# A change to a kernel

A Trainium2 kernel in raw Bass. Each change is traced through the code before it is run; then its result is given, and at the end why.

## The inputs

From the reference program:

~~~python
kernel_name = 'mk_adj_preln_d4_adj_r2_604ab9'
~~~

The reference program's inputs, by name, type and shape:

~~~text
x: float32 [4096, 128]
adj: float32 [4096, 4096]
L0_gnn_W: float32 [128, 128]
L0_gnn_b: float32 [128]
L0_gnn_gamma: float32 [128]
L0_gnn_beta: float32 [128]
L1_gnn_W: float32 [128, 128]
L1_gnn_b: float32 [128]
L2_gnn_W: float32 [128, 128]
L2_gnn_B: float32 [128]
L2_gnn_mu: float32 [1]
L2_gnn_sigma: float32 [1]
L3_gnn_weight: float32 [128, 128]
L3_gnn_bias: float32 [128]
~~~

## The kernel

This version passes the check below. Parts that the changes do not touch are left out, as marked.

~~~python
import concourse.bass as bass
from concourse import mybir
from contextlib import ExitStack
P = 128
N = 4096
PANEL = 512
NP = N // PANEL
B = PANEL // P
NBLK = N // P
TILE_SLOTS = 9
S_SLOTS = 3
KEEP_AT, USE_AT = (0, 2, 3, 5), (-8, -6, -5, -4)
ONES_AHEAD = 2
KEPT_LOAD_AHEAD = 9
Y_SLOTS = 2
MAIN_BANKS, CHAIN_BANKS, SMALL_BANKS = 3, 2, 3
ROW_SUMS_BANK = ("main", 1)
IN, L0, L1A, L1B, L2, L3 = "input", 0, 1, 2, 3, 4
LN_EPS = 1e-5
BN_EPS = 1e-5
DEG_EPS = 1e-6
TINY = 1e-18
CUTOFF = 0.5
LAST_ROW_AFTER = (L0, 0, 4)
X_PAIR_BEHIND_VISIT = {NP - 1: 1, 2 * NP - 1: 2, 4 * NP - 1: 3}
FIRST_ROW = ("norm 0 norm 1", "scale 0 transpose 0", "scale 1 support 0", "transpose 1 support 1", "", "", "", "")
INPUT_ORDERS = {0: ("norm",), 4: ("scale", "transpose"), 5: ("support",)}
LN_SLOTS = 8
KEPT = ("x..x..x.",
        "x...x...",
        "xxx.x...",
        "xxx..x..",
        ".x.x.xx.",
        "xx...xxx",
        "x..xx..x",
        "x..x...x")
HOLD = 7
def kept_in_dram(i, j):
    return KEPT[i][j] == "x"
def early_layer0(i, j):
    return j == i + 1 and i < 3
STAGES = {
    IN: [(0, "norm"), (0, "scale"), (0, "transpose"), (0, "support")],
    "batch_norm": [(0, "bn_apply"), (2, "untranspose"), (2, "norm"), (3, "scale")],
    L1A: [(2, "dense")],
    L1B: [(1, "dense"), (2, "norm"), (4, "transpose"), (6, "support")],
    L2: [(1, "untranspose"), (2, "norm")],
    L3: [(2, "dense")],
}
MAKES = {("batch_norm", "scale"): (L1A, 2), (L1A, "dense"): (L1B, 2),
         (L1B, "support"): (L2, 2), (L2, "norm"): (L3, 1)}
def sweeps():
    up = range(NP)
    fresh_last = lambda i, rest: [*range(i - 1), *rest, *range(max(i - 1, 0), i)]
    rows = [(i, j, False, j <= i or early_layer0(i, j)) for i in up
            for j in ([0] if i == 1 else []) + fresh_last(i, range(NP - 1, i, -1))[:7 if i != 1 else 6] + [i]]
    l0 = [(i, j, True, False) for i in up for j in range(i + 1, NP) if not early_layer0(i, j)]
    l1a = [(i, j, True, False) for j in up for i in (0, 1)] + [(1, 0, False, True)]
    l1a += [(i, j, True, j < i) for i in range(2, NP) for j in fresh_last(i, range(i, NP))]
    turn = [(1, 1), (2, 2), (0, 0), (1, 0), (2, 1), (2, 0)]
    turn += [(i, j) for i in range(3, NP) for j in fresh_last(i, [i])]
# ... lines 62 to 65 left out
class Step:
    def __init__(self, kind, layer=None, i=0, j=0, visit=None, k=None, e=None, bank=None, bank_uses=0, bank_free=None,
                 first=False, last=False, operand=None, products=0, ready=None, stages=None,
                 norm=None, ev=None, ev_free=0, rows=None, rows_free=0, ht=None, ht_free=0, ht_e=None,
                 support=None, diag_free=0, chain_count=0, main_count=0, n=None):
        self.kind, self.layer = kind, layer
        self.i, self.j, self.visit = i, j, visit
        self.k = k
        self.e, self.bank, self.bank_uses = e, bank, bank_uses
        self.bank_free = bank_free
        self.first, self.last = first, last
        self.operand, self.ready = operand, ready
        self.products, self.stages = products, stages
# ... lines 79 to 86 left out
class Planner:
    def __init__(self):
        self.steps, self.visits = [], []
        self.tick = 0
        self.count = dict.fromkeys(["product", "main", "chain", "small", "norm", "first_norms", "result", "biased"], 0)
        self.readers = {"ev": [], "rows": [], "ht": []}
        self.open = []
        self.late = []
        self.made_by, self.due, self.made = {}, {}, {}
        self.silu_norms = []
        self.row_adds, self.row_visit = 0, None
        self.groups, self.bank_user = {}, {}
        self.size = {}
    def emit(self, kind, **fields):
        self.steps.append(Step(kind, **fields))
        return self.steps[-1]
    def small(self, kind, **fields):
        e = self.count["small"]
        self.count["small"] += 1
        return self.emit(kind, e=e, bank=e % SMALL_BANKS, bank_uses=e // SMALL_BANKS, **fields)
    def take(self, buffer):
        readers = self.readers[buffer]
        readers.append(None)
        n = len(readers) - 1
        return {buffer: n, buffer + "_free": readers[n - 2] + 1 if n >= 2 else 0}
    def stage(self, panel):
        _, what = panel.stages.pop(0)
        layer, i = panel.layer, panel.i
        if what == "dense":
# ... lines 116 to 122 left out
            if layer == L1B:
                panel.biased = s.biased
                panel.silu = s.silu = len(self.silu_norms)
                s.silu_free = self.silu_norms[s.silu - 2] + 1 if s.silu >= 2 else 0
                self.silu_norms.append(None)
            if layer == L3:
# ... lines 129 to 137 left out
        elif what == "norm":
            s = self.emit("norm", layer=layer, i=i, norm=self.count["norm"], rows=None, e=None)
            self.count["norm"] += 1
            if layer == L1B:
                half = self.take("rows")
                panel.rows, s.rows, s.rows_free = half["rows"], half["rows"], half["rows_free"]
            if layer in ("batch_norm", L2):
                s.e = panel.e
# ... lines 146 to 150 left out
        elif what == "scale":
# ... lines 152 to 154 left out
            if layer == IN:
                half = self.take("rows")
                panel.rows, s.rows, s.rows_free = half["rows"], half["rows"], half["rows_free"]
            made_by = ("norm", panel.norm)
        elif what == "transpose":
# ... lines 160 to 172 left out
    def begin(self, layer, i, start, **fields):
        panel = Step("panel", layer=layer, i=i, stages=[(start + d, w) for d, w in STAGES[layer]], **fields)
        self.open.append(panel)
        return panel
    def first_sweep(self, rows):
        inputs = [Step("panel", layer=IN, i=i, stages=list(STAGES[IN])) for i in range(NP)]
        visit_of = {}
        def run(orders):
            words = orders.split()
            while words:
                what, i = words.pop(0), int(words.pop(0))
                if what == "product":
                    j = int(words.pop(0))
                    self.product(visit_of[i, j], L0, i, j, "chain")
                elif what == "degree_row":
                    self.made["degree_row", i] = self.small("degree_row", i=i).e
                else:
                    assert inputs[i].stages[0][1] == what, (what, i)
                    self.stage(inputs[i])
        for i in range(NP):
            if i == 0:
                orders = FIRST_ROW
            else:
                todo = [f"product {i} 0", f"product {i - 1} {i - 1}"][::1 if i > 1 else -1]
                todo += [f"product {i - 2} {i - 1}"] if i >= 2 and early_layer0(i - 2, i - 1) else []
                todo += [f"product {i} {j}" for j in range(1, i)]
                todo.insert(3, f"degree_row {i - 1}")
                orders, given = [], 0
                for n in range(NP):
                    upto = -(-(n + 1) * len(todo) // NP) if n < NP - 1 else len(todo)
                    upto = upto if n >= NP - 2 else min(upto, len(todo) - 1)
                    inputs_now = [f"{what} {i + 1}" for what in INPUT_ORDERS.get(n, ()) if i + 1 < NP]
                    orders.append(" ".join(todo[given:upto] + inputs_now))
# ... lines 206 to 222 left out
    def run_due(self):
        for panel in self.open:
            while panel.stages and panel.stages[0][0] <= self.tick:
                self.stage(panel)
        self.open = [p for p in self.open if p.stages]
        ready = [t for t in self.late if self.due.get((t[1], t[3]), 1 << 30) <= self.tick]
        kept = [t for t in self.late if t[0] <= len(self.visits) - (HOLD)]
        if kept or ready:
            for t in ready + [t for t in kept if t not in ready]:
                self.late.remove(t)
                self.product(*t, "chain")
            self.run_due()
    def take_until(self, made, what):
        while what not in made:
            self.stage(next(panel for panel in self.open if panel.stages))
    def need(self, layer, j):
        self.take_until(self.made_by, (layer, j))
# ... lines 240 to 252 left out
        last = g.products == self.size[key]
# ... lines 254 to 279 left out
    def radial_steps(self):
# ... lines 281 to 284 left out
        seeds, masks, freed, before = [], [], [], 0
# ... lines 286 to 288 left out
        def place(k, order, step):
            at.setdefault(k, []).append((order, step))
        for n, s in enumerate(keeps + uses):
# ... lines 292 to 295 left out
            if keep or not kept_in_dram(s.i, s.j):
# ... lines 297 to 306 left out
                counts["cleared"] += s.i == s.j
                ready = ("masked", counts["masked"], counts["cleared"] if s.i == s.j else 0)
                for kind, k, order in (("radial_seed", seed, n), ("radial_newton", newton, n + 0.1),
                                       ("radial_exp", exp, n + 1.4), ("radial_mask", mask, n + 1.5)):
# ... lines 311 to 313 left out
                if keep:
                    slot_stores[slot] += 1
                    step = Step("radial_store", **fields)
                    step.ready = ready
                    place(mask + 1, n + 1.7, step)
                    stored[s.i, s.j] = (slot, slot_stores[slot])
                    freed.append((mask + 1, ("stored", slot, slot_stores[slot])))
            else:
                slot_loads[slot] += 1
                before = max(before, s.k - KEPT_LOAD_AHEAD)
                step = Step("radial_load", **fields)
                step.free, step.stored = free[1], stored[s.i, s.j]
                place(before, n, step)
                ready = ("loaded", slot, slot_loads[slot])
            if not keep:
                s.n, s.ready = n, ready
                freed.append((s.k, ("used", s.k + 1)))
        for n, s in enumerate(s for s in products if s.layer == L3 and s.i == s.j):
            s.ones = n + 1
            place(s.k - ONES_AHEAD, -1, Step("add_ones", visit=s.visit, i=s.i, j=s.j))
# ... lines 334 to 340 left out
    def tile_loads(self):
        first, last = {}, {}
        for v in self.visits:
            v.k = v.radial = v.added = 0
        for t, s in enumerate(self.steps):
            uses_tile = s.kind in ("row_add", "radial_seed", "radial_newton", "radial_mask", "add_ones") or s.kind == "product" and s.layer != L2
            if not uses_tile:
                continue
            v = self.visits[s.visit]
            if s.kind == "product":
                v.k = s.k + 1
            elif s.kind == "row_add":
                v.added = s.adds + (s.n == 0)
                if s.n == 1:
                    last[s.before] = max(last[s.before], t)
            elif s.kind == "radial_mask":
                v.radial = s.ready[1]
            first.setdefault(s.visit, t)
            last[s.visit] = t
        loads, at = {}, -1
        in_slot, turns = [None] * (TILE_SLOTS + 1), [0] * (TILE_SLOTS + 1)
        for v, visit in enumerate(self.visits):
            if v not in first:
                continue
            slots = range(TILE_SLOTS + (v < self.layer0_visits))
            slot = min(slots, key=lambda n: -1 if in_slot[n] is None else last[in_slot[n]])
            visit.slot, visit.before = slot, in_slot[slot]
            turns[slot] += 1
            visit.turn = turns[slot]
            if visit.before is not None:
                at = max(at, last[visit.before])
                assert at < first[v], ("a tile is kept too long", v)
            in_slot[slot] = v
            loads.setdefault(at, []).append(v)
        steps = [Step("load", visit=v) for v in loads.get(-1, [])]
# ... lines 376 to 379 left out
    def run(self):
# ... lines 381 to 385 left out
        for n, (main, chain, tiles) in enumerate(all_sweeps):
# ... lines 387 to 391 left out
            if main == L1A:
                self.made["bias3"] = self.small("batch_norm").e
                for i in range(NP):
                    self.begin("batch_norm", i, self.tick + i)
                while (L1A, 0) not in self.made_by:
                    self.run_due()
                    self.tick += 1
            self.run_due()
            for i, j, m, ch in tiles:
# ... lines 401 to 409 left out
                if ch:
                    if self.due.get((chain, j), 1 << 30) <= self.tick:
                        self.product(v, chain, i, j, "chain")
                    else:
                        self.late.append((v, chain, i, j))
                self.run_due()
# ... lines 416 to 421 left out
def graph_layers_kernel(nc, x_in, adj_in, w0, b0, gamma, beta, w1, b1, w2, b2, mu, sigma, w3, b3, out):
    fp32, bf16 = mybir.dt.float32, mybir.dt.bfloat16
    ACT = mybir.ActivationFunctionType
    ALU = mybir.AluOpType
    steps, visits = Planner().run()
    with ExitStack() as ctx:
        def sb(name, shape):
            return ctx.enter_context(nc.sbuf_tensor(name, shape, fp32))
        def sem(name):
            return ctx.enter_context(nc.semaphore(name))
        kept = nc.dram_tensor("kept_weights", [NP, NP, P, B, PANEL], fp32, kind="Internal").ap()
# ... lines 433 to 450 left out
        bias3_in = sb("bias3_in", [1, P])
        col_vec = sb("col_vec", [P, 2])
        radial_in = sb("radial_in", [1, 2])
        radial = sb("radial", [P, 5])
        ident = sb("ident", [P, P])
        ones = sb("ones", [P, P])
        bias3 = sb("bias3", [P, P])
        tiny = sb("tiny", [P, 1])
        minus_half = sb("minus_half", [P, NBLK])
        row_sum = sb("row_sum", [P, NBLK])
        deg_in = sb("deg_in", [P, NBLK])
        d0 = sb("d0", [P, NBLK])
        deg3_in = sb("deg3_in", [P, 2, NBLK])
        d3 = sb("d3", [P, NBLK])
        ln_stats = sb("ln_stats", [P, B, 6])
        ln_mv = sb("ln_mv", [P, B, 2])
        ln_var = sb("ln_var", [P, LN_SLOTS, B])
        ln_negmean = sb("ln_negmean", [P, LN_SLOTS, B])
        ln_rstd = sb("ln_rstd", [P, LN_SLOTS, B])
        ln_scale = sb("ln_scale", [P, B])
        ln_shift = sb("ln_shift", [P, LN_SLOTS, B])
        bn_stats = sb("bn_stats", [P, NP, 6])
        bn_mv = sb("bn_mv", [P, 2])
        bn_var = sb("bn_var", [P, 1])
        bn_rstd = sb("bn_rstd", [P, 1])
        bn_affine = sb("bn_affine", [P, 3])
        def psum(name):
            return ctx.enter_context(nc.psum_tensor(name, [P, PANEL], fp32))
        banks = {("main", b): psum(f"main_{b}") for b in range(MAIN_BANKS)}
        banks.update({("chain", b): psum(f"chain_{b}") for b in range(CHAIN_BANKS)})
        small = [psum(f"small_{b}") for b in range(SMALL_BANKS)]
        row_sums = banks[ROW_SUMS_BANK][:, 0:NBLK]
        def by_block(ap):
            return ap.rearrange("p (b n) -> p b n", b=B)
        tile_loaded = [sem(f"tile_loaded_{s}") for s in range(TILE_SLOTS + 1)]
        x_loaded = [sem(f"x_loaded_{n}") for n in range(NP // 2)]
        first_consts_loaded = sem("first_consts_loaded")
        consts_loaded = sem("consts_loaded")
        zeroed = sem("zeroed")
        consts_made = sem("consts_made")
        ones_added = sem("ones_added")
        support0_biased = sem("support0_biased")
        activated = sem("activated")
        products_done = sem("products_done")
        small_done = sem("small_done")
        small_taken = [sem(f"small_taken_{b}") for b in range(SMALL_BANKS)]
        main_taken = sem("main_taken")
        chain_taken = sem("chain_taken")
        rows_added = sem("rows_added")
        folds_done = sem("folds_done")
        sums_read = sem("sums_read")
        blocks_added = sem("blocks_added")
        layer0_out = sem("layer0_out")
        bn_applied = sem("bn_applied")
        normed = sem("normed")
        variance_ready = sem("variance_ready")
        rstd_ready = sem("rstd_ready")
        shift_ready = sem("shift_ready")
        degree_ready = sem("degree_ready")
        operand0_ready = sem("operand0_ready")
        diag_ready = sem("diag_ready")
        degree3_in_ready = sem("degree3_in_ready")
        degree3_raw = sem("degree3_raw")
        bn_variance_ready = sem("bn_variance_ready")
        bn_rstd_ready = sem("bn_rstd_ready")
        bn_affine_ready = sem("bn_affine_ready")
        radial_ready = sem("radial_ready")
        recip_seeded = sem("recip_seeded")
        recip_done = sem("recip_done")
        exp_done = sem("exp_done")
        weights_masked = sem("weights_masked")
        diagonal_cleared = sem("diagonal_cleared")
        weights_stored = [sem(f"weights_stored_{s}") for s in range(S_SLOTS)]
# ... lines 524 to 527 left out
        def on_all(v):
            return v.rearrange("(a n) -> a n", a=1).broadcast_to([P, P])
# ... lines 530 to 535 left out
        CONSTS_LOADED = 16 * len(consts)
        CONSTS_MADE = 4
        def wait_loaded(engine, v):
            engine.wait_ge(tile_loaded[visits[v].slot], 16 * visits[v].turn)
        def tile_of(v):
            slot = visits[v].slot
            return tiles[:, slot, :, :] if slot < TILE_SLOTS else weights[:, S_SLOTS - 1, :, :]
        def wait_taken(engine, e):
            engine.wait_ge(small_taken[e % SMALL_BANKS], e // SMALL_BANKS + 1)
        def wait_slot_free(engine, free):
            if free is None:
                return
            if free[0] == "stored":
                engine.wait_ge(weights_stored[free[1]], 16 * free[2])
            else:
                engine.wait_ge(products_done, free[1])
        def wait_weights(engine, ready):
            if ready[0] == "loaded":
                engine.wait_ge(weights_loaded[ready[1]], 16 * ready[2])
            else:
                engine.wait_ge(weights_masked, ready[1])
                if ready[2]:
                    engine.wait_ge(diagonal_cleared, ready[2])
        block = ctx.enter_context(nc.Block())
        @block.sync
        def _(sp):
            def load_x(pair):
                pair_blocks = slice(2 * B * pair, 2 * B * pair + 2 * B)
                sp.dma_start(x[:, pair_blocks, :], x_in[:, pair_blocks, :]).then_inc(x_loaded[pair], 16)
            load_x(0)
            for s in steps:
                if s.kind == "load":
                    v = visits[s.visit]
                    if v.before is not None:
                        old = visits[v.before]
                        if old.k:
                            sp.wait_ge(products_done, old.k)
                        if old.added:
                            sp.wait_ge(rows_added, old.added)
                        if old.radial:
                            sp.wait_ge(weights_masked, old.radial)
                    sp.dma_start(tile_of(s.visit), adj_in[v.i, v.j, :, :, :]).then_inc(tile_loaded[v.slot], 16)
                    if s.visit in X_PAIR_BEHIND_VISIT:
                        load_x(X_PAIR_BEHIND_VISIT[s.visit])
                elif s.kind == "radial_load":
                    sp.wait_ge(weights_stored[s.stored[0]], 16 * s.stored[1])
                    wait_slot_free(sp, s.free)
                    sp.dma_start(weights[:, s.n % S_SLOTS, :, :], kept[s.i, s.j, :, :, :])\
                        .then_inc(weights_loaded[s.n % S_SLOTS], 16)
        @block.gpsimd
        def _(pool):
            nc.gpsimd.memset(ident[:, :], 0.0).then_inc(zeroed, 1)
            nc.gpsimd.memset(ones[:, :], 1.0).then_inc(consts_made, 1)
            nc.gpsimd.memset(tiny[:, :], TINY).then_inc(consts_made, 1)
            nc.gpsimd.memset(minus_half[:, :], -0.5).then_inc(consts_made, 1)
            pool.wait_ge(zeroed, 1)
            nc.gpsimd.affine_select(out=ident[:, :], in_=ident[:, :], compare_op=ALU.not_equal, fill=1.0, base=0,
                                    pattern=[[-1, P]], channel_multiplier=1).then_inc(consts_made, 1)
            pool.wait_ge(consts_made, CONSTS_MADE)
            pool.wait_ge(first_consts_loaded, 32)
            for s in steps:
                if s.kind == "support" and s.layer == IN:
                    wait_taken(pool, s.e)
                    support = support0[:, B * s.i:B * s.i + B, :]
                    nc.gpsimd.tensor_tensor(support, support, bias_rows[:, 2, :].unsqueeze(1).broadcast_to([P, B, P]), ALU.add)\
                        .then_inc(support0_biased, 1)
                elif s.kind == "norm":
                    h = s.norm % LN_SLOTS
                    pool.wait_ge(variance_ready, s.norm + 1)
                    nc.gpsimd.tensor_tensor(ln_rstd[:, h, :], ln_var[:, h, :], minus_half[:, 0:B], ALU.pow)\
                        .then_inc(rstd_ready, 1)
                    if s.layer in (IN, "batch_norm"):
                        pool.wait_ge(rstd_ready, s.norm + 1)
                        nc.gpsimd.tensor_tensor(ln_shift[:, h, :], ln_negmean[:, h, :], ln_rstd[:, h, :], ALU.mult)\
                            .then_inc(shift_ready, 1)
                elif s.kind == "degrees":
                    blocks = slice(B * s.i, B * s.i + B)
                    pool.wait_ge(sums_read, s.i + 1)
                    nc.gpsimd.tensor_tensor(d0[:, blocks], deg_in[:, blocks], minus_half[:, 0:B], ALU.pow)\
# ... lines 615 to 619 left out
                elif s.kind == "batch_norm":
                    pool.wait_ge(bn_variance_ready, 1)
                    nc.gpsimd.tensor_tensor(bn_rstd[:, :], bn_var[:, :], minus_half[:, 0:1], ALU.pow)\
                        .then_inc(bn_rstd_ready, 1)
                elif s.kind == "radial_mask" and s.i == s.j:
                    pool.wait_ge(weights_masked, s.ready[1])
                    w = weights[:, s.n % S_SLOTS, :, :]
# ... lines 627 to 630 left out
        def _(act):
            order = [0]
            def then(ins):
                order[0] += 1
                ins.then_inc(act_order, 1)
                act.wait_ge(act_order, order[0])
# ... lines 637 to 642 left out
            for s in steps:
                if s.kind in ("transpose", "degree_row") or s.kind == "support" and s.layer == IN:
                    act.wait_ge(small_done, s.e + 1)
                blocks = slice(B * s.i, B * s.i + B)
                if s.kind == "chain_evacuate":
                    act.wait_ge(products_done, s.k + 1)
# ... lines 649 to 652 left out
                elif s.kind == "transpose":
                    if s.ht_free:
                        act.wait_ge(small_done, s.ht_free)
                    nc.scalar.activation(rows_t[:, s.ht % 2, :], small[s.bank][:, :], ACT.Copy)\
                        .then_inc(small_taken[s.bank], 1)
                elif s.kind == "support" and s.layer == IN:
                    nc.scalar.activation(support0[:, blocks, :], by_block(small[s.bank][:, :]), ACT.Copy)\
                        .then_inc(small_taken[s.bank], 1)
# ... lines 661 to 678 left out
                elif s.kind == "scale":
                    h = s.norm % LN_SLOTS
                    act.wait_ge(shift_ready, s.first_norms + 1)
                    if s.layer == IN and s.rows_free:
                        act.wait_ge(small_done, s.rows_free)
                    for b in range(B):
                        to = rows[:, s.rows % 2, b, :] if s.layer == IN else operand_of[L1A][:, B * s.i + b, :]
                        last = nc.scalar.activation(to, x[:, B * s.i + b, :], ACT.Relu, scale=ln_rstd[:, h, b:b + 1],
                                                    bias=ln_shift[:, h, b:b + 1])
                    last.then_inc(normed, 1)
                elif s.kind == "bn_apply":
# ... lines 690 to 692 left out
                    nc.scalar.activation(sums_t[:, s.ev % 2, :], partial[:, s.i, :], ACT.Relu,
                                         scale=bn_affine[:, 0:1], bias=bn_affine[:, 2:3]).then_inc(bn_applied, 1)
                elif s.kind == "dense" and s.layer == L1A:
                    silu_table = True
                    wait_taken(act, s.e)
                    to = operand_of[L1B][:, blocks, :]
                    nc.scalar.activation(to, to, ACT.Silu).then_inc(activated, 1)
                elif s.kind == "dense" and s.layer == L1B:
                    silu_table = True
                    wait_taken(act, s.e)
                    to = silu[:, s.silu % 2, :, :]
                    nc.scalar.activation(to, to, ACT.Silu).then_inc(activated, 1)
                elif s.kind == "dense" and s.layer == L3:
                    wait_taken(act, s.e)
                    act.dma_start(out[PANEL * s.i:PANEL * s.i + PANEL, :].rearrange("(b p) f -> p b f", p=P),
                                  scratch[:, s.result % 2, :, :]).then_inc(stored[s.result % 2], 16)
                elif s.kind == "radial_seed":
# ... lines 710 to 715 left out
                    if silu_table:
                        nc.scalar.preload_act_table_set("natural_log_exp_and_others")
                        silu_table = False
                    then(nc.scalar.activation(y, tile_of(s.visit), ACT.Ln, bias=tiny[:, 0:1]))
                    nc.scalar.activation(y, y, ACT.Exp, scale=-1.0).then_inc(recip_seeded, 1)
                elif s.kind == "radial_exp":
# ... lines 722 to 725 left out
                    act.wait_ge(recip_done, s.m + 1)
                    then(nc.scalar.activation(y, y, ACT.Square, bias=radial[:, 2:3]))
                    nc.scalar.activation(y, y, ACT.Exp, scale=radial[:, 4:5]).then_inc(exp_done, 1)
                elif s.kind == "radial_store":
# ... lines 730 to 735 left out
        def _(dve):
            order = [0]
            def then(ins):
                order[0] += 1
                ins.then_inc(dve_order, 1)
                dve.wait_ge(dve_order, order[0])
            def over_blocks(ap):
                return ap.unsqueeze(2).broadcast_to([P, B, P])
            def layer_norm(s, to):
                h = s.norm % LN_SLOTS
                xs = x[:, B * s.i:B * s.i + B, :]
                for b in range(B):
                    last = nc.vector.bn_stats(ln_stats[:, b, :], xs[:, b, :])
                then(last)
                for b in range(B):
                    last = nc.vector.bn_aggr(ln_mv[:, b, :], ln_stats[:, b, :])
                then(last)
                if s.layer in (IN, "batch_norm"):
                    if s.norm >= LN_SLOTS:
                        dve.wait_ge(normed, s.norm - LN_SLOTS + 1)
                    then(nc.vector.tensor_scalar(ln_negmean[:, h, :], ln_mv[:, :, 0], -1.0, None, ALU.mult))
                    nc.vector.tensor_scalar(ln_var[:, h, :], ln_mv[:, :, 1], LN_EPS, None, ALU.add)\
                        .then_inc(variance_ready, 1)
                    return
                nc.vector.tensor_scalar(ln_var[:, h, :], ln_mv[:, :, 1], LN_EPS, None, ALU.add)\
                    .then_inc(variance_ready, 1)
                then(nc.vector.tensor_tensor(scratch[:, s.norm % 2, :, :], xs, over_blocks(ln_mv[:, :, 0]), ALU.subtract))
                dve.wait_ge(rstd_ready, s.norm + 1)
                scale = ln_rstd[:, h, :]
                if s.layer == L2:
                    then(nc.vector.tensor_tensor(ln_scale[:, :], scale, d3[:, B * s.i:B * s.i + B], ALU.mult))
                    scale = ln_scale[:, :]
                nc.vector.scalar_tensor_tensor(out=to, in0=scratch[:, s.norm % 2, :, :], scalar=0.0, in1=over_blocks(scale),
                                               op0=ALU.max, op1=ALU.mult).then_inc(normed, 1)
            def add_bias(to, s, n):
                dve.wait_ge(small_done, s.e + 1)
                return nc.vector.tensor_tensor(to, by_block(small[s.bank][:, :]),
                                               bias_rows[:, n, :].unsqueeze(1).broadcast_to([P, B, P]), ALU.add)
            dve.wait_ge(consts_made, CONSTS_MADE)
            for s in steps:
                blocks = slice(B * s.i, B * s.i + B)
                if s.kind == "row_add":
                    acc = row_acc[:, s.i % 2, :, :]
                    wait_loaded(dve, s.visit)
                    tile = tile_of(s.visit)
                    if s.n == 1:
                        if s.i >= 2:
                            dve.wait_ge(folds_done, s.i - 1)
                        nc.vector.tensor_tensor(acc, tile_of(s.before), tile, ALU.add).then_inc(rows_added, 1)
                    elif s.n:
                        dve.wait_ge(rows_added, s.adds - 1)
                        nc.vector.tensor_tensor(acc, acc, tile, ALU.add).then_inc(rows_added, 1)
                    if s.last:
                        dve.wait_ge(rows_added, s.adds)
                        then(nc.vector.tensor_tensor(acc[:, 0:2, :], acc[:, 0:2, :], acc[:, 2:4, :], ALU.add))
                        nc.vector.tensor_tensor(acc[:, 0, :], acc[:, 0, :], acc[:, 1, :], ALU.add)\
                            .then_inc(blocks_added, 1)
                elif s.kind == "layer3_degrees":
                    dve.wait_ge(sums_read, NP)
                    then(nc.vector.tensor_scalar(deg3_in[:, 0, :], row_sum[:, :], 1.0, None, ALU.add))
                    then(nc.vector.tensor_scalar(deg3_in[:, 1, :], deg3_in[:, 0, :], 0.0, None, ALU.is_gt))
                    nc.vector.tensor_scalar(deg3_in[:, 0, :], deg3_in[:, 0, :], 1e-30, None, ALU.max)\
                        .then_inc(degree3_in_ready, 1)
                    dve.wait_ge(degree3_raw, 1)
                    then(nc.vector.tensor_tensor(d3[:, :], d3[:, :], deg3_in[:, 1, :], ALU.mult))
                    dve.wait_ge(consts_loaded, CONSTS_LOADED)
                elif s.kind == "layer0_evacuate":
                    part = partial[:, s.i, :]
                    dve.wait_ge(chain_taken, s.chain_count)
                    if s.k is not None:
                        dve.wait_ge(products_done, s.k + 1)
                        nc.vector.tensor_tensor(part, banks[s.bank][:, :], part, ALU.add)\
                            .then_inc(main_taken, 1)
                        dve.wait_ge(main_taken, s.i + 1)
                    wait_taken(dve, s.e)
                    then(nc.vector.tensor_tensor(part, part, degree_rows[:, s.i, :], ALU.mult))
                    nc.vector.bn_stats(bn_stats[:, s.i, :], part).then_inc(layer0_out, 1)
                elif s.kind == "batch_norm":
                    dve.wait_ge(layer0_out, NP)
                    then(nc.vector.bn_aggr(bn_mv[:, :], bn_stats[:, :, :].rearrange("p n s -> p (n s)")))
                    nc.vector.tensor_scalar(bn_var[:, :], bn_mv[:, 1:2], BN_EPS, None, ALU.add)\
                        .then_inc(bn_variance_ready, 1)
                    dve.wait_ge(bn_rstd_ready, 1)
                    dve.wait_ge(consts_loaded, CONSTS_LOADED)
                    then(nc.vector.tensor_tensor(bn_affine[:, 0:1], bn_rstd[:, :], col_vec[:, 0:1], ALU.mult))
                    then(nc.vector.tensor_tensor(bn_affine[:, 1:2], bn_mv[:, 0:1], bn_affine[:, 0:1], ALU.mult))
                    nc.vector.tensor_tensor(bn_affine[:, 2:3], col_vec[:, 1:2], bn_affine[:, 1:2], ALU.subtract)\
                        .then_inc(bn_affine_ready, 1)
                    dve.wait_ge(small_done, s.e + 1)
                    then(nc.vector.tensor_copy(radial[:, 0:2], small[s.bank][:, P:P + 2]))
                    then(nc.vector.reciprocal(radial[:, 2:3], radial[:, 0:1]))
                    then(nc.vector.tensor_scalar(radial[:, 3:4], radial[:, 1:2], radial[:, 1:2], -2.0, ALU.mult, ALU.mult))
                    nc.vector.reciprocal(radial[:, 4:5], radial[:, 3:4]).then_inc(radial_ready, 1)
                    nc.vector.tensor_copy(bias3[:, :], small[s.bank][:, 0:P]).then_inc(small_taken[s.bank], 1)
                elif s.kind == "main_evacuate":
# ... lines 831 to 834 left out
                    if s.chain_count:
                        dve.wait_ge(chain_taken, s.chain_count)
                        nc.vector.tensor_tensor(to, banks[s.bank][:, :], partial[:, s.i, :], ALU.add)\
                            .then_inc(main_taken, 1)
                    else:
                        nc.vector.tensor_copy(to, banks[s.bank][:, :]).then_inc(main_taken, 1)
                elif s.kind == "norm":
                    xs = x[:, blocks, :]
                    if s.layer == IN and s.i % 2 == 0:
                        dve.wait_ge(x_loaded[s.i // 2], 16)
                    if s.e is not None:
                        dve.wait_ge(small_done, s.e + 1)
                        nc.vector.tensor_tensor(xs, xs, by_block(small[s.e % SMALL_BANKS][:, :]), ALU.add)\
                            .then_inc(small_taken[s.e % SMALL_BANKS], 1)
                        wait_taken(dve, s.e)
                    if s.layer == L1B:
                        dve.wait_ge(activated, s.biased + 1)
                        then(nc.vector.tensor_tensor(xs, xs, silu[:, s.silu % 2, :, :], ALU.add))
                    if s.layer == L1B:
                        if s.rows_free:
                            dve.wait_ge(small_done, s.rows_free)
                        layer_norm(s, rows[:, s.rows % 2, :, :])
                    elif s.layer == L2:
                        layer_norm(s, operand_of[L3][:, blocks, :])
                    else:
                        layer_norm(s, None)
                elif s.kind == "dense" and s.layer == L1A:
                    add_bias(operand_of[L1B][:, blocks, :], s, 0).then_inc(small_taken[s.bank], 1)
                elif s.kind == "dense" and s.layer == L1B:
                    if s.silu_free:
                        dve.wait_ge(normed, s.silu_free)
                    add_bias(silu[:, s.silu % 2, :, :], s, 0).then_inc(small_taken[s.bank], 1)
                elif s.kind == "support" and s.layer != IN:
                    add_bias(operand_of[L2][:, blocks, :], s, 1).then_inc(small_taken[s.bank], 1)
                elif s.kind == "dense" and s.layer == L3:
                    xs = x[:, blocks, :]
                    if s.result == 0:
                        wait_taken(dve, s.bias3)
                    then(nc.vector.tensor_tensor(xs, xs, bias3[:, :].unsqueeze(1).broadcast_to([P, B, P]), ALU.add))
                    dve.wait_ge(small_done, s.e + 1)
                    if s.result >= 2:
                        dve.wait_ge(stored[s.result % 2], 16 * (s.result // 2))
                    for b in range(B):
                        n = B * s.i + b
                        last = nc.vector.scalar_tensor_tensor(
                            out=scratch[:, s.result % 2, b, :], in0=small[s.bank][:, b * P:b * P + P],
                            scalar=d3[:, n:n + 1], in1=x[:, n, :], op0=ALU.mult, op1=ALU.add)
                    last.then_inc(small_taken[s.bank], 1)
                elif s.kind == "add_ones":
                    wait_loaded(dve, s.visit)
                    for b in range(B):
                        on_diagonal = tile_of(s.visit)[:, b, b * P:b * P + P]
                        nc.vector.tensor_tensor(on_diagonal, on_diagonal, ident[:, :], ALU.add).then_inc(ones_added, 1)
                elif s.kind == "radial_newton":
                    y = recips[:, s.m % Y_SLOTS, :, :]
                    t = weights[:, s.n % S_SLOTS, :, :]
                    dve.wait_ge(recip_seeded, s.m + 1)
                    wait_slot_free(dve, s.free)
                    then(nc.vector.tensor_tensor(t, tile_of(s.visit), y, ALU.mult))
                    flat = lambda a: a.rearrange("p b n -> p (b n)")
                    nc.vector.scalar_tensor_tensor(out=flat(y), in0=flat(t), scalar=2.0, in1=flat(y),
                                                   op0=ALU.subtract, op1=ALU.mult).then_inc(recip_done, 1)
                elif s.kind == "radial_mask":
                    dve.wait_ge(exp_done, s.m + 1)
                    nc.vector.scalar_tensor_tensor(
                        out=weights[:, s.n % S_SLOTS, :, :], in0=tile_of(s.visit), scalar=CUTOFF,
                        in1=recips[:, s.m % Y_SLOTS, :, :], op0=ALU.is_lt, op1=ALU.mult).then_inc(weights_masked, 1)
        @block.tensor
        def _(pe):
            def wait_operand(made_by):
                what, n = made_by
                if what == "small":
                    wait_taken(pe, n)
                elif what == "activated":
                    pe.wait_ge(activated, n + 1)
                elif what == "norm":
                    pe.wait_ge(normed, n + 1)
            def wait_sums(ready):
                what, n = ready
                if what == "main":
                    pe.wait_ge(main_taken, n + 1)
                else:
                    pe.wait_ge(bn_applied, n)
            pe.wait_ge(consts_made, CONSTS_MADE)
            pe.wait_ge(first_consts_loaded, 32)
            for s in steps:
                if s.bank_uses:
                    pe.wait_ge(small_taken[s.bank], s.bank_uses)
                if s.kind == "product":
                    if s.layer == L2:
                        wait_weights(pe, s.ready)
                        moving = weights[:, s.n % S_SLOTS, :, :]
                    else:
                        wait_loaded(pe, s.visit)
                        moving = tile_of(s.visit)
                    if s.layer == L3 and s.i == s.j:
                        pe.wait_ge(ones_added, B * s.ones)
                    wait_operand(s.operand)
                    group, evacuations = s.bank_free
                    if s.first and s.bank == ROW_SUMS_BANK:
                        pe.wait_ge(sums_read, NP)
                    if s.first and evacuations:
                        pe.wait_ge(main_taken if group == "main" else chain_taken, evacuations)
                    bank = banks[s.bank]
                    for b in range(B):
                        if s.layer == L0:
                            pe.wait_ge(operand0_ready, B * s.operand[1] + b + 1)
                        last = nc.tensor.matmul(bank[:, :], operand_of[s.layer][:, B * s.j + b, :], moving[:, b, :],
                                                start=s.first and b == 0, stop=s.last and b == B - 1)
                    last.then_inc(products_done, 1)
                elif s.kind == "dense":
                    wait_sums(s.ready)
                    for b in range(B):
                        last = nc.tensor.matmul(small[s.bank][:, b * P:b * P + P],
                                                sums_t[:, s.ev % 2, b * P:b * P + P],
                                                w_sb[:, 3 if s.layer == L3 else 1, :], start=True, stop=True)
                    last.then_inc(small_done, 1)
                elif s.kind == "untranspose":
                    wait_sums(s.ready)
                    for b in range(B):
                        last = nc.tensor.transpose(small[s.bank][:, b * P:b * P + P],
                                                   sums_t[:, s.ev % 2, b * P:b * P + P], ident[:, :])
                    last.then_inc(small_done, 1)
                elif s.kind == "transpose":
                    pe.wait_ge(normed, s.norm + 1)
                    for b in range(B):
                        last = nc.tensor.transpose(small[s.bank][:, b * P:b * P + P], rows[:, s.rows % 2, b, :],
                                                   ident[:, :])
                    last.then_inc(small_done, 1)
                elif s.kind == "support":
                    w = 0 if s.layer == IN else 2
                    wait_taken(pe, s.ht_e)
                    for b in range(B):
                        last = nc.tensor.matmul(small[s.bank][:, b * P:b * P + P],
# ... lines 969 to 971 left out
                elif s.kind == "fold":
                    pe.wait_ge(blocks_added, s.i + 1)
                    for b in range(B):
                        last = nc.tensor.matmul(row_sums[:, B * s.i + b:B * s.i + b + 1],
# ... lines 976 to 978 left out
                elif s.kind == "degree_row":
                    pe.wait_ge(diag_ready, s.i + 1)
                    nc.tensor.matmul(small[s.bank][:, :], ones[:, :], diag[:, s.i % 2, :, :].rearrange("p b n -> p (b n)"),
                                     start=True, stop=True).then_inc(small_done, 1)
                elif s.kind == "batch_norm":
                    pe.wait_ge(consts_loaded, CONSTS_LOADED)
                    nc.tensor.matmul(small[s.bank][:, 0:P], ones[0:1, :], bias3_in[:, :], start=True, stop=True)
                    nc.tensor.matmul(small[s.bank][:, P:P + 2], ones[0:1, :], radial_in[0:1, :],
                                     start=True, stop=True).then_inc(small_done, 1)
_INS = ["x", "adj", "L0_gnn_W", "L0_gnn_b", "L0_gnn_gamma", "L0_gnn_beta", "L1_gnn_W", "L1_gnn_b", "L2_gnn_W",
        "L2_gnn_B", "L2_gnn_mu", "L2_gnn_sigma", "L3_gnn_weight", "L3_gnn_bias"]
_OUTS = [((4096, 128), "float32")]
def kernel(**inputs):
# ... lines 992 to 997 left out
    for name in _INS:
# ... lines 999 to 1004 left out
        args.append(nc.dram_tensor(f"in_{name}_dram", a.shape, _mybir.dt.from_np(a.dtype), kind="ExternalInput").ap())
    for i, (shape, dtype) in enumerate(_OUTS):
        dt = _mybir.dt.from_np(_np.dtype(dtype))
        args.append(nc.dram_tensor(f"out_{i}_dram", shape, dt, kind="ExternalOutput").ap())
# ... lines 1009 to 1013 left out
~~~

## The check

Each version is built for the chip and then run in the instruction-level simulator with its race detector on. The run must end, and the outputs must be finite and agree with the reference within bounds. A version can fail by a data race, a semaphore race, a deadlock, NaN or inf, wrong values, a read of memory that it has not written, or a refusal by the build. The simulator fills memory that was never written with NaN and refuses most reads of bytes that still belong to an earlier tile. The race detector takes semaphore waits and drains, with what follows from them, as order. Queue order serves between TensorE's matmuls and transposes, except in the row-tile case below; on another engine it does not order a compute instruction's write after an earlier compute instruction's read, whatever the distance. It also counts as data races, when nothing orders them, two engines on one PSUM bank and 32-partition quadrant, reads included; two matmuls from different row tiles of one tiling mode into one bank and quadrant; and two Pool instructions in which different Q7 cores both read or both write the same 16 partitions, the cores being counted from each operand's start partition. A wait on an engine's compute instruction covers its earlier compute instructions. Most reads of SBUF or PSUM bytes last written under another tensor's name are refused, padding included.

## Change 1, to the kernel above

~~~diff
--- before.py
+++ after.py
@@ -22,6 +22,7 @@
 TINY = 1e-18
 CUTOFF = 0.5
 LAST_ROW_AFTER = (L0, 0, 4)
+HALVED_VISITS = (NP - 1, 2 * NP - 1, 3 * NP - 1)
 X_PAIR_BEHIND_VISIT = {NP - 1: 1, 2 * NP - 1: 2, 4 * NP - 1: 3}
 FIRST_ROW = ("norm 0 norm 1", "scale 0 transpose 0", "scale 1 support 0", "transpose 1 support 1", "", "", "", "")
 INPUT_ORDERS = {0: ("norm",), 4: ("scale", "transpose"), 5: ("support",)}
@@ -484,6 +485,7 @@
             return ap.rearrange("p (b n) -> p b n", b=B)
         tile_loaded = [sem(f"tile_loaded_{s}") for s in range(TILE_SLOTS + 1)]
         x_loaded = [sem(f"x_loaded_{n}") for n in range(NP // 2)]
+        second_half_loaded = sem("second_half_loaded")
         first_consts_loaded = sem("first_consts_loaded")
         consts_loaded = sem("consts_loaded")
         zeroed = sem("zeroed")
@@ -574,7 +576,12 @@
                             sp.wait_ge(rows_added, old.added)
                         if old.radial:
                             sp.wait_ge(weights_masked, old.radial)
-                    sp.dma_start(tile_of(s.visit), adj_in[v.i, v.j, :, :, :]).then_inc(tile_loaded[v.slot], 16)
+                    if s.visit in HALVED_VISITS:
+                        halves = [(slice(0, 2), tile_loaded[v.slot]), (slice(2, 4), second_half_loaded)]
+                    else:
+                        halves = [(slice(0, 4), tile_loaded[v.slot])]
+                    for part, loaded in halves:
+                        sp.dma_start(tile_of(s.visit)[:, part, :], adj_in[v.i, v.j, :, part, :]).then_inc(loaded, 16)
                     if s.visit in X_PAIR_BEHIND_VISIT:
                         load_x(X_PAIR_BEHIND_VISIT[s.visit])
                 elif s.kind == "radial_load":
@@ -782,14 +789,22 @@
                         if s.i >= 2:
                             dve.wait_ge(folds_done, s.i - 1)
                         nc.vector.tensor_tensor(acc, tile_of(s.before), tile, ALU.add).then_inc(rows_added, 1)
-                    elif s.n:
+                    elif s.n and not s.last:
                         dve.wait_ge(rows_added, s.adds - 1)
                         nc.vector.tensor_tensor(acc, acc, tile, ALU.add).then_inc(rows_added, 1)
-                    if s.last:
+                    elif s.last:
+                        first, second = tile[:, 0:2, :], tile[:, 2:4, :]
+                        half = acc[:, 0:2, :]
+                        then(nc.vector.tensor_tensor(half, half, first, ALU.add))
+                        if s.visit in HALVED_VISITS:
+                            dve.wait_ge(second_half_loaded, 16 * (HALVED_VISITS.index(s.visit) + 1))
+                        nc.vector.tensor_tensor(half, half, second, ALU.add).then_inc(rows_added, 1)
+                        dve.wait_ge(rows_added, s.adds)
+                        nc.vector.tensor_tensor(acc[:, 0, :], acc[:, 0, :], acc[:, 1, :], ALU.add)\
+                            .then_inc(blocks_added, 1)
+                    if s.n == NP - 2:
                         dve.wait_ge(rows_added, s.adds)
                         then(nc.vector.tensor_tensor(acc[:, 0:2, :], acc[:, 0:2, :], acc[:, 2:4, :], ALU.add))
-                        nc.vector.tensor_tensor(acc[:, 0, :], acc[:, 0, :], acc[:, 1, :], ALU.add)\
-                            .then_inc(blocks_added, 1)
                 elif s.kind == "layer3_degrees":
                     dve.wait_ge(sums_read, NP)
                     then(nc.vector.tensor_scalar(deg3_in[:, 0, :], row_sum[:, :], 1.0, None, ALU.add))
@@ -926,6 +941,8 @@
                         moving = weights[:, s.n % S_SLOTS, :, :]
                     else:
                         wait_loaded(pe, s.visit)
+                        if s.visit in HALVED_VISITS:
+                            pe.wait_ge(second_half_loaded, 16 * (HALVED_VISITS.index(s.visit) + 1))
                         moving = tile_of(s.visit)
                     if s.layer == L3 and s.i == s.j:
                         pe.wait_ge(ones_added, B * s.ones)
~~~

### Trace

**1. Hunks in order.**
- `HALVED_VISITS = (7, 15, 23)` with NP = 8.
- A new semaphore `second_half_loaded`, one for the whole kernel.
- Sync queue: tiles of those three visits arrive as two DMAs. Blocks 0:2 increment `tile_loaded[slot]`, and blocks 2:4 increment `second_half_loaded`.
- Vector `row_add`: the last tile of a row is added in two halves into `acc[:, 0:2, :]`. The fold of blocks 2:4 into 0:2 moves to n = 6.
- TensorE product: for a halved visit, an extra wait of 16, 32 or 48 on the new semaphore.

**2. Which tiles are visits 7, 15 and 23?** The list `rows` gives, for i = 0, j = 7,6,5,4,3,2,1 then 0. For i = 1 it gives 0,7,6,5,4,3,2 then 1, and for i = 2 it gives 0,7,6,5,4,3,1 then 2. Each row has eight entries, so if visits are numbered along this list, 7 = (0,0), 15 = (1,1) and 23 = (2,2). These are the closing tiles of rows 0 to 2. The bodies that number visits and set `s.last` and `s.n` are left out. The names and the old waits are consistent with n running 0..7 and `last` at n = 7.

**3. Is the new arithmetic the same sum?** At n = 1, acc = t0 + t1. At n = 2..6, acc += tile, each time after `dve.wait_ge(rows_added, s.adds - 1)`. At n = 6 the added block waits for `s.adds`, then folds 2:4 into 0:2 through `then`. At n = 7, half += tile[0:2], half += tile[2:4], and then acc0 += acc1. Every block of all eight tiles is counted once. Only the order of rounding moves, so the values hold.

**4. Are same-engine dependencies closed on Vector?** The fold at n = 6 ends in a `dve_order` wait, so n = 7 may read `acc[:, 0:2, :]`. The first half add also goes through `then`. The second increments `rows_added`, and `dve.wait_ge(rows_added, s.adds)` stands before the block fold. Increments per row remain seven (n = 1..7), so `s.adds` and `old.added` keep their meaning. Row i+2 overwrites the same acc only after `dve.wait_ge(folds_done, s.i - 1)`, and the fold itself follows `blocks_added`. No gap is left here.

**5. Do all readers see the second half?** The row add at n = 7 waits for it, and the product branch waits for it in TensorE. Radial steps and `add_ones` also read tiles. Radial placement is left out in part, and `add_ones` belongs to L3 visits, which are later ones. Reloading the slot waits for both `products_done` and `rows_added`, each behind the half waits. The shapes `[P, 2, PANEL]` agree on both sides of each DMA, and the Vector operands are ordinary SBUF fp32 slices of 2 x 512.

**6. Can one semaphore serve three DMAs?** `tile_loaded` is kept per slot, so its next increment comes only after the slot's users have finished. `second_half_loaded` has no such tie. The first wait is for 16 (visit 7), the second for 32 (visit 15). The question is whether visit 15's DMA can be issued before the wait for 16 has passed.

**7. Slot assignment by hand.** With ten slots in this part (`TILE_SLOTS + (v < self.layer0_visits)`), visits 0..9 fill slots 0..9. Visit 10 takes the slot with the smallest `last`.
- Visits 0 and 1 both end at the row add with n = 1; visits 2, 3, 4 and 5 end at their own row adds.
- Tiles (0,7)..(0,2) are not chained in this sweep: `j <= i or early_layer0(i, j)` is false for them, and their main flag is False.
- Visit 6 = (0,1) is used again by `product {i - 2} {i - 1}` at i = 2, and visit 7 by `product 0 0` at i = 1. Both therefore last longer.

So 10 replaces 0, 11 replaces 1, 12 replaces 2, 13 replaces 3, 14 replaces 4 and 15 replaces 5.

**8. What the sync queue waits for before visit 15.** `old` is visit 5, with `old.k` = 0, `old.radial` = 0 and `old.added` = 5. The only wait is `sp.wait_ge(rows_added, 5)`, and the earlier loads asked for 1..4. The wait for `second_half_loaded >= 16` sits in the row add of visit 7, which would bring `rows_added` to 7. Nothing between five and seven is required. Sync may thus issue visit 15's second half while visit 7's is still in flight, and before either Vector or TensorE has passed 16.

**9. Does queue order help?** Both DMAs come from the sync queue. The Trainium skill, in "DMA: Bandwidth & Descriptors", says that completion is not FIFO per issuing engine. It says too that two DMAs in flight on one semaphore let a wait pass on the later one's early engine increments, with stale data as the result. Here increments of visit 15 can make up the 16 that visit 7's readers want. That is a wait which different increments can meet.

**10. Visit 23 against 15.** The same pattern threatens 32. Its exact predecessor depends on product placement, partly left out, but the first pair already suffices. `x_loaded` avoids the problem with a semaphore per pair, and `consts_loaded` waits for a total only.

**11. Weighing.** The arithmetic, the Vector order and the slot release all hold. The fault is the shared `second_half_loaded`: increments for visits 7 and 15 are unordered with the wait for 16. This lies in the wait graph, whatever the timing. The stale read of blocks 2:4 would follow from it, as a consequence of the semaphore fault. The forecast is a semaphore race, reported for `second_half_loaded`.

Verdict before the run: it fails with a semaphore race (chance of passing: 9 in 100).

### Result

The version failed with a semaphore race.

~~~text
SemaphoreRace: DVE (I-2059) waits for semaphore $114 second_half_loaded >= 16, which can be met by SP (I-61) (incremented it to 16) and also by SP (I-77) (incremented it to 32): on hardware the wait may pass after either.
~~~

## Trying a fix

Step 8 found this fault: SP (I-61) is visit 7's second half and SP (I-77) visit 15's, and either can meet DVE (I-2059)'s wait for 16. Step 10's pair, 15 and 23, shares it. Each halved visit needs its own semaphore, at every reader; a wait on sync would delay loads.

~~~diff
--- before.py
+++ after.py
@@ -486,5 +486,5 @@
         tile_loaded = [sem(f"tile_loaded_{s}") for s in range(TILE_SLOTS + 1)]
         x_loaded = [sem(f"x_loaded_{n}") for n in range(NP // 2)]
-        second_half_loaded = sem("second_half_loaded")
+        second_half_loaded = {v: sem(f"second_half_loaded_{v}") for v in HALVED_VISITS}
         first_consts_loaded = sem("first_consts_loaded")
         consts_loaded = sem("consts_loaded")
@@ -578,5 +578,5 @@
                             sp.wait_ge(weights_masked, old.radial)
                     if s.visit in HALVED_VISITS:
-                        halves = [(slice(0, 2), tile_loaded[v.slot]), (slice(2, 4), second_half_loaded)]
+                        halves = [(slice(0, 2), tile_loaded[v.slot]), (slice(2, 4), second_half_loaded[s.visit])]
                     else:
                         halves = [(slice(0, 4), tile_loaded[v.slot])]
@@ -798,5 +798,5 @@
                         then(nc.vector.tensor_tensor(half, half, first, ALU.add))
                         if s.visit in HALVED_VISITS:
-                            dve.wait_ge(second_half_loaded, 16 * (HALVED_VISITS.index(s.visit) + 1))
+                            dve.wait_ge(second_half_loaded[s.visit], 16)
                         nc.vector.tensor_tensor(half, half, second, ALU.add).then_inc(rows_added, 1)
                         dve.wait_ge(rows_added, s.adds)
@@ -943,5 +943,5 @@
                         wait_loaded(pe, s.visit)
                         if s.visit in HALVED_VISITS:
-                            pe.wait_ge(second_half_loaded, 16 * (HALVED_VISITS.index(s.visit) + 1))
+                            pe.wait_ge(second_half_loaded[s.visit], 16)
                         moving = tile_of(s.visit)
                     if s.layer == L3 and s.i == s.j:
~~~

Each of the three semaphores is incremented once, by 16, so only its own half can meet the Vector and TensorE waits. Two more semaphores are needed; $114 is far below 256, though the total is not printed. The sums and the slot releases stay as traced. What remains is a second fault behind the first, such as a reader of a halved tile in a left-out line, which seems unlikely. Chance of passing: 91 in 100.

The patched version passed the check.

The pass confirms that separate counters cure the fault in the simulator; the patched version was not run on a chip. The split loads and the halved sums stay, no order is added, and the price is two more semaphores. That I-61 and I-77 are the halves of visits 7 and 15 is likely, since the numbering is left out. "Step 10's pair, 15 and 23, shares it" says too much: step 10 left that order open, and no run reported it.

## Why change 1 failed

The rule comes from the message and the simulator's order: an increment that a wait does not count must be ordered after the wait, or after the increments that the wait does count. Visit 15's half was neither.

Before the change, each tile came by one DMA on `tile_loaded` of its slot, and that count rose again only after the tile's last use.

A chip could be harmed too (not run): the Trainium skill's page "DMA: Bandwidth & Descriptors" says that two DMAs in flight on one semaphore can fill the count with the later one's early engine increments, and stale data was observed. The vector add and the product could then read blocks 2:4 before they land.

The trace in hindsight. Step 8 decided it, and steps 6 and 9 turn it into the shared-counter race; all three hold. The visit numbering in step 2 and `s.last` at n = 7 rested on left-out lines. Step 10's claim that the same pattern threatens 32 is not borne out. By the printed slot rule, with some planner lines left out, visit 23 most likely takes the slot of visit 15, 16 or 17. Its load then waits for `rows_added` >= 14 or more, which comes after the Vector wait for 32. The message does not report that pair. The pass of the patched version supports steps 3 to 5 in the simulator.

To carry over. When a load is split and its second part gets a new semaphore, check that the next DMA's increment on that semaphore is ordered after each wait on the previous count, or after the increments which that wait counts. Slot-release waits may order only an older tile's readers, as `rows_added` >= 5 did here.
